# A change to a kernel

A Trainium2 kernel in Tile for eight cores. Each change is traced through the code before it is run; then its result is given, and at the end why.

## The inputs

From the reference program:

~~~python
kernel_name = 'mk_vit_tower_d1_tok_img2048_r4_c12fca'
~~~

The reference program's inputs, by name, type and shape, before any split over the cores:

~~~text
x: bfloat16 [8, 256, 64, 2]
L0_tok_log_dt: bfloat16 [256]
L0_tok_B_ri: bfloat16 [256, 64, 2]
L0_tok_inv_A_real: bfloat16 [256, 64]
L0_tok_A_imag: bfloat16 [256, 64]
L0_attn_w_in: bfloat16 [2048, 512]
L0_attn_w_param: bfloat16 [2064, 512]
L0_attn_w_out: bfloat16 [512, 1024]
L0_ffn_Wr: bfloat16 [32, 512]
L0_ffn_br: bfloat16 [32]
L0_ffn_W1: bfloat16 [32, 256, 512]
L0_ffn_W2: bfloat16 [32, 512, 256]
L0_ffn_Ws1: bfloat16 [512, 512]
L0_ffn_Ws2: bfloat16 [512, 512]
~~~

## The kernel

This version passes the check below.

~~~python
import concourse.bass as bass
import concourse.tile as tile
from concourse import mybir
from concourse.masks import make_identity
from concourse.kernels.custom_comms.mesh import tile_mesh_allgather_device, tile_mesh_alltoall_device
BF = mybir.dt.bfloat16
F32 = mybir.dt.float32
AF = mybir.ActivationFunctionType
ALU = mybir.AluOpType
GROUPS = [list(range(8))]
CORES = ("core_a", "core_b", "hbm")
CT_ = 128
def input_shard_spec():
    return {
        "x": (None, CORES, None, None),
        "L0_tok_log_dt": (CORES,),
        "L0_tok_B_ri": (CORES, None, None),
        "L0_tok_inv_A_real": (CORES, None),
        "L0_tok_A_imag": (CORES, None),
        "L0_ffn_W1": (CORES, None, None),
        "L0_ffn_W2": (CORES, None, None),
    }
def kernel(tc, ins, outs):
    nc = tc.nc
    out = outs[0]
    V, G, S, T = nc.vector, nc.gpsimd, nc.scalar, nc.tensor
    S.preload_act_table_set("natural_log_exp_and_others")
    from contextlib import ExitStack
    with ExitStack() as es:
        cst = es.enter_context(tc.sbuf_pool(name="cst", bufs=1))
        wts = es.enter_context(tc.sbuf_pool(name="wts", bufs=1))
        act = es.enter_context(tc.sbuf_pool(name="act", bufs=1))
        lp = es.enter_context(tc.sbuf_pool(name="lp", bufs=1))
        xgp = es.enter_context(tc.sbuf_pool(name="xgp", bufs=2))
        drp = es.enter_context(tc.tile_pool(name="drp", bufs=2, space=bass.MemoryType.DRAM))
        rlp = es.enter_context(tc.sbuf_pool(name="rlp", bufs=8))
        eatt = ExitStack()
        atw = eatt.enter_context(tc.sbuf_pool(name="atw", bufs=1))
        cx = act.tile([128, 2, 128], BF, name="cx")
        nar = act.tile([16, 2, 64], BF, name="nar")
        nai = act.tile([16, 2, 64], BF, name="nai")
        nb = act.tile([16, 2, 64, 2], BF, name="nb")
        ldt = act.tile([128, 16], BF, name="ldt")
        brb = cst.tile([128, 32], BF, name="brb")
        for a in range(2):
            nc.sync.dma_start(cx[:, a, :], ins["x"][:, a * 16:(a + 1) * 16].rearrange("c h n r -> c h (n r)"))
        nc.gpsimd.dma_start(nai[:], ins["L0_tok_A_imag"].rearrange("(a h) n -> h a n", a=2))
        nc.scalar.dma_start(nar[:], ins["L0_tok_inv_A_real"].rearrange("(a h) n -> h a n", a=2))
        nc.scalar.dma_start(nb[:], ins["L0_tok_B_ri"].rearrange("(a h) n r -> h a n r", a=2))
        for a in range(2):
            nc.gpsimd.dma_start(ldt[a * 64:(a + 1) * 64, :],
                                ins["L0_tok_log_dt"][a * 16:(a + 1) * 16].unsqueeze(0).to_broadcast([64, 16]))
        nc.scalar.dma_start(brb[:], ins["L0_ffn_br"][:].unsqueeze(0).to_broadcast([128, 32]))
        w_inT = atw.tile([128, 4, 2048], BF, name="w_inT")
        wbc = atw.tile([128, 4, 2, 1024], BF, name="wbc")
        wdt = atw.tile([128, 4, 16], BF, name="wdt")
        w_outT = atw.tile([128, 8, 512], BF, name="w_outT")
        wrT = wts.tile([128, 4, 32], BF, name="wrT")
        w1T = wts.tile([128, 4, 1024], BF, name="w1T")
        w2T = wts.tile([128, 2, 2048], BF, name="w2T")
        ws1T = wts.tile([128, 4, 512], BF, name="ws1T")
        ws2T = wts.tile([128, 4, 512], BF, name="ws2T")
        ident = cst.tile([128, 128], BF, name="ident")
        make_identity(nc, ident[:])
        identf = cst.tile([16, 16], F32, name="identf")
        V.tensor_copy(identf[:], ident[:16, :16])
        epsb = cst.tile([128, 1], F32, name="epsb")
        V.memset(epsb[:], 1.0e-5)
        onesd = cst.tile([128, 128], BF, name="onesd")
        V.memset(onesd[:], 1.0 / 512.0)
        selS = cst.tile([72, 8], BF, name="selS")
        V.memset(selS[:], 0.0)
        for k in range(3):
            V.tensor_copy(selS[32 * k:32 * k + 8, :], ident[32 * k:32 * k + 8, 32 * k:32 * k + 8])
        cmask = cst.tile([128, 2, 64], BF, name="cmask")
        V.memset(cmask[:], 0.0)
        for par in range(2):
            rows = slice(64 * par, 64 * par + 64)
            G.affine_select(out=cmask[rows], in_=cmask[rows], pattern=[[1, 2], [2, 64]], compare_op=ALU.is_ge,
                            fill=1.0e30, base=-par, channel_multiplier=-2)
        hT = act.tile([128, 8, 4, 32], BF, name="hT")
        PE, PL = mybir.EngineType.PE, mybir.EngineType.Pool
        with tc.sbuf_pool(name="tk", bufs=1) as tk, tc.psum_pool(name="tkp", bufs=1) as tkp, \
                tc.manual_schedule(engines={PL}):
            w_parT = tk.tile([128, 4, 2064], BF, name="w_parT")
            nc.sync.dma_start_transpose(w_parT[:], ins["L0_attn_w_param"][:, :])
            nc.sync.dma_start_transpose(w_inT[:], ins["L0_attn_w_in"][:, :])
            pT = tkp.tile([128, 320], BF, name="pT")
            for i, src in enumerate((nar[:].rearrange("h a n -> h (a n)"), nai[:].rearrange("h a n -> h (a n)"),
                                     nb[:, :, :, 0].rearrange("h a n -> h (a n)"),
                                     nb[:, :, :, 1].rearrange("h a n -> h (a n)"))):
                T.transpose(pT[:, i * 16:(i + 1) * 16], src, ident[:16, :16])
            cxv = cx[:].rearrange("p a (n r) -> p (a n) r", r=2)
            for r in range(2):
                T.transpose(pT[:, 64 + 128 * r:192 + 128 * r], cxv[:, :, r], ident[:])
            prm = tk.tile([128, 4, 16], F32, name="prm")
            V.tensor_copy(prm[:].rearrange("p a h -> p (a h)"), pT[:, 0:64])
            dt = tk.tile([128, 16], F32, name="dt")
            ex = tk.tile([128, 16], F32, name="ex")
            S.activation(dt[:], ldt[:], AF.Exp)
            S.activation(ex[:], prm[:, 0, :], AF.Exp)
            cc = tk.tile([128, 2, 8, 16], BF, name="cc")
            cn = tk.tile([128, 2, 8, 16], BF, name="cn")
            S.copy(cc[:, 0].rearrange("p c h -> p (c h)"), pT[:, 64:192])
            S.mul(cc[:, 1].rearrange("p c h -> p (c h)"), pT[:, 192:320], -1.0)
            S.mul(cn[:, 0].rearrange("p c h -> p (c h)"), pT[:, 192:320], -1.0)
            S.mul(cn[:, 1].rearrange("p c h -> p (c h)"), pT[:, 64:192], -1.0)
            def t16(n):
                return tk.tile([128, 16], F32, name=n)
            u, v, u2, v2, p_, pp, den, rr, q_ = (t16(n) for n in ("u", "v", "u2", "v2", "p_", "pp", "den", "rr", "q_"))
            stt = V.scalar_tensor_tensor
            stt(u[:], ex[:], -0.5, dt[:], op0=ALU.mult, op1=ALU.mult)
            stt(v[:], prm[:, 1, :], 0.5, dt[:], op0=ALU.mult, op1=ALU.mult)
            V.tensor_mul(v2[:], v[:], v[:])
            V.tensor_scalar(p_[:], u[:], -1.0, 1.0, op0=ALU.mult, op1=ALU.add)
            V.tensor_mul(pp[:], p_[:], p_[:])
            V.tensor_add(den[:], pp[:], v2[:])
            V.reciprocal(rr[:], den[:])
            V.tensor_mul(u2[:], u[:], u[:])
            V.tensor_add(q_[:], u2[:], v2[:])
            V.tensor_scalar(q_[:], q_[:], -1.0, 1.0, op0=ALU.mult, op1=ALU.add)
            DP = [tk.tile([128, 2, 16], F32, name="dp%d" % k) for k in range(9)]
            V.tensor_mul(DP[0][:, 0, :], q_[:], rr[:])
            stt(DP[0][:, 1, :], v[:], 2.0, rr[:], op0=ALU.mult, op1=ALU.mult)
            for k in range(1, 9):
                sq = tk.tile([128, 2, 16], F32, name="sq%d" % k)
                P = DP[k - 1]
                V.tensor_mul(sq[:], P[:], P[:])
                stt(DP[k][:, 1, :], P[:, 0, :], 2.0, P[:, 1, :], op0=ALU.mult, op1=ALU.mult)
                V.tensor_sub(DP[k][:, 0, :], sq[:, 0, :], sq[:, 1, :])
            sw, psw, vsw, ga, gb_ = (t16(n) for n in ("sw", "psw", "vsw", "ga", "gb_"))
            GP = tk.tile([128, 2, 4, 16], F32, name="GP")
            stt(sw[:], dt[:], 2.0, rr[:], op0=ALU.mult, op1=ALU.mult)
            G.tensor_mul(psw[:], p_[:], sw[:])
            G.tensor_mul(vsw[:], v[:], sw[:])
            G.tensor_mul(ga[:], prm[:, 2, :], psw[:])
            G.tensor_mul(gb_[:], prm[:, 3, :], vsw[:])
            G.tensor_sub(GP[:, 0, 0, :], ga[:], gb_[:])
            G.tensor_mul(ga[:], prm[:, 2, :], vsw[:])
            G.tensor_mul(gb_[:], prm[:, 3, :], psw[:])
            G.tensor_add(GP[:, 1, 0, :], ga[:], gb_[:])
            QF = tk.tile([128, 2, 16, 16], F32, name="QF")
            QB = tk.tile([128, 2, 128, 16], BF, name="QB")
            V.memset(QF[:, 0, 0, :], 1.0)
            V.memset(QF[:, 1, 0, :], 0.0)
            for k in range(7):
                m = 1 << k
                big = m >= 32
                Q, dty = (QB, BF) if big else (QF, F32)
                if big:
                    d = tk.tile([128, 2, 16], BF, name="db%d" % k)
                    V.tensor_copy(d[:], DP[k][:])
                else:
                    d = DP[k]
                if m == 16:
                    V.tensor_copy(QB[:, :, 0:16, :], QF[:])
                out_ = QF if m < 16 else QB
                t1 = tk.tile([128, 2, m, 16], dty, name="qa%d" % k)
                t2 = tk.tile([128, 2, m, 16], dty, name="qb%d" % k)
                dre = d[:, 0, :].unsqueeze(1).unsqueeze(1).to_broadcast([128, 2, m, 16])
                dim = d[:, 1, :].unsqueeze(1).to_broadcast([128, m, 16])
                V.tensor_mul(t1[:], Q[:, :, 0:m, :], dre)
                V.tensor_mul(t2[:, 0, :, :], Q[:, 1, 0:m, :], dim)
                V.tensor_mul(t2[:, 1, :, :], Q[:, 0, 0:m, :], dim)
                V.tensor_sub(out_[:, 0, m:2 * m, :], t1[:, 0], t2[:, 0])
                V.tensor_add(out_[:, 1, m:2 * m, :], t1[:, 1], t2[:, 1])
            for i in range(2):
                m = 1 << i
                d = DP[7 + i]
                g1 = tk.tile([128, 2, m, 16], F32, name="g1%d" % i)
                g2 = tk.tile([128, 2, m, 16], F32, name="g2%d" % i)
                G.tensor_mul(g1[:], GP[:, :, 0:m, :], d[:, 0, :].unsqueeze(1).unsqueeze(1).to_broadcast([128, 2, m, 16]))
                G.tensor_mul(g2[:, 0], GP[:, 1, 0:m, :], d[:, 1, :].unsqueeze(1).to_broadcast([128, m, 16]))
                G.tensor_mul(g2[:, 1], GP[:, 0, 0:m, :], d[:, 1, :].unsqueeze(1).to_broadcast([128, m, 16]))
                G.tensor_sub(GP[:, 0, m:2 * m, :], g1[:, 0], g2[:, 0])
                G.tensor_add(GP[:, 1, m:2 * m, :], g1[:, 1], g2[:, 1])
            GN = tk.tile([128, 2, 4, 16], BF, name="GN")
            G.tensor_copy(GN[:], GP[:])
            CP = tk.tile([128, 2, 4, 8, 16], BF, name="CP")
            c1 = tk.tile([128, 2, 4, 8, 16], BF, name="c1")
            c2 = tk.tile([128, 2, 4, 8, 16], BF, name="c2")
            for r in range(2):
                G.tensor_mul(c1[:, r], GN[:, 0].unsqueeze(2).to_broadcast([128, 4, 8, 16]),
                             cc[:, r].unsqueeze(1).to_broadcast([128, 4, 8, 16]))
                G.tensor_mul(c2[:, r], GN[:, 1].unsqueeze(2).to_broadcast([128, 4, 8, 16]),
                             cn[:, r].unsqueeze(1).to_broadcast([128, 4, 8, 16]))
            G.tensor_add(CP[:], c1[:], c2[:])
            for k in range(4):
                wv = w_parT[:, k, :].rearrange("p (h j) -> p h j", j=129)
                for b in range(2):
                    S.copy(wbc[:, k, b, :].rearrange("p (h d) -> p h d", d=64), wv[:, :, 1 + 64 * b:65 + 64 * b])
                S.copy(wdt[:, k, :], wv[:, :, 0])
            send1 = tk.tile([128, 8, 4, 32], BF, name="send1")
            pks = [tkp.tile([128, 16, 4, 8], F32, name="pk%d" % hh) for hh in range(2)]
            for h in range(16):
                for r in range(2):
                    for hh in range(2):
                        rows = slice(hh * 64, hh * 64 + 64)
                        T.matmul(pks[hh][:, h, :, :], QB[rows, r, :, h], CP[rows, r, :, :, h], start=(r == 0), stop=(r == 1))
            for hh in range(2):
                (V.tensor_copy if hh == 0 else S.copy)(
                    send1[:, :, :, hh * 16:(hh + 1) * 16].rearrange("p c a h -> p c a h"),
                    pks[hh][:].rearrange("p h a c -> p c a h"))
            tile_mesh_alltoall_device(tc, hT[:].rearrange("p r a h -> p r (a h)"),
                                      send1[:].rearrange("p c a h -> p c (a h)"), replica_groups=GROUPS)
        nc.sync.dma_start_transpose(w_outT[:], ins["L0_attn_w_out"][:, :])
        nc.sync.dma_start_transpose(wrT[:], ins["L0_ffn_Wr"][:, :])
        nc.sync.dma_start_transpose(ws1T[:], ins["L0_ffn_Ws1"][:, :])
        nc.sync.dma_start_transpose(w1T[:], ins["L0_ffn_W1"].rearrange("e m d -> (e m) d"))
        nc.sync.dma_start_transpose(w2T[:], ins["L0_ffn_W2"].rearrange("e d m -> (e d) m"))
        nc.sync.dma_start_transpose(ws2T[:], ins["L0_ffn_Ws2"][:, :])
        h2b = act.tile([128, 4, 256], BF, name="h2b")
        hs = act.tile([128, 4, 256], BF, name="hs")
        xs = act.tile([128, 2, 4 * CT_], BF, name="xs")
        zero = act.tile([8, 256], F32, name="zero")
        V.memset(zero[:], 0.0)
        ps_ = es.enter_context(tc.psum_pool(name="psm", bufs=1))
        psa = es.enter_context(tc.psum_pool(name="psa", bufs=2))
        at = eatt.enter_context(tc.sbuf_pool(name="at", bufs=2))
        atl = eatt.enter_context(tc.sbuf_pool(name="atl", bufs=4))
        def pt_a(shape, dt=F32, i=0):
            return ps_.tile(shape, dt, name="pa%d" % i, tag="pa%d" % i)
        def pt_b(shape, dt=F32):
            return psa.tile(shape, dt, name="pb", tag="pb")
        def pt_c(i, shape, dt=F32):
            return ps_.tile(shape, dt, name="pc%d" % i, tag="pc%d" % i)
        st_ = [dict() for _ in range(2)]
        def ln1(ch):
            d_ = st_[ch]
            hv = d_["hv"] = hT[:, 4 * ch:4 * ch + 4, :, :].rearrange("p r a h -> p a r h")
            st = pt_c(ch, [128, 2, 128])
            cen = at.tile([128, 4, 128], F32, name="cen1")
            sq = at.tile([128, 4, 128], BF, name="sqr1")
            rstd = at.tile([128, 128], F32, name="rstd1")
            for a in range(4):
                T.matmul(st[:, 0, :], onesd[:], hv[:, a], start=(a == 0), stop=(a == 3))
            for a in range(4):
                V.tensor_tensor(cen[:, a, :].rearrange("p (r h) -> p r h", r=4), hv[:, a],
                                st[:, 0, :].rearrange("p (r h) -> p r h", r=4), op=ALU.subtract)
            S.activation(sq[:], cen[:], AF.Square)
            yield
            for a in range(4):
                T.matmul(st[:, 1, :], onesd[:], sq[:, a, :], start=(a == 0), stop=(a == 3))
            S.activation(rstd[:], st[:, 1, :], AF.Ln, bias=epsb[:])
            S.activation(rstd[:], rstd[:], AF.Exp, scale=-0.5)
            xn1 = d_["xn1"] = at.tile([128, 4, 128], BF, name="xn1")
            V.tensor_mul(xn1[:], cen[:], rstd[:].unsqueeze(1).to_broadcast([128, 4, 128]))
            yield
            pd = pt_c(2 + ch, [128, 16])
            for k in range(4):
                T.matmul(pd[:], xn1[:, k, :], wdt[:, k, :], start=(k == 0), stop=(k == 3))
            ab = at.tile([128, 16], F32, name="ab")
            sp = at.tile([128, 16], F32, name="sp")
            spz = d_["spz"] = at.tile([8, 256], F32, name="spz")
            S.activation(ab[:], pd[:], AF.Abs)
            S.activation(ab[:], ab[:], AF.Exp, scale=-1.0)
            S.activation(ab[:], ab[:], AF.Ln, bias=1.0)
            V.scalar_tensor_tensor(sp[:], pd[:], 0.0, ab[:], op0=ALU.max, op1=ALU.add)
            nc.gpsimd.dma_start(spz[:].rearrange("z (t h) -> z t h", h=16), sp[:])
        def proj(ch):
            d_ = st_[ch]
            xn1 = d_["xn1"]
            XT = d_["XT"] = at.tile([128, 128, 8], BF, name="XT")
            BT = d_["BT"] = at.tile([128, 128, 8], BF, name="BT")
            CT = d_["CT"] = at.tile([128, 128, 8], BF, name="CT")
            CS = d_["CS"] = at.tile([128, 128, 8], BF, name="CS")
            SR = d_["SR"] = at.tile([128, 128, 8], BF, name="SR")
            Xp = d_["Xp"] = at.tile([128, 16, 64], BF, name="Xp")
            dst_ = {"x": XT, "r": SR, "b": BT, "c": CT}
            turn = -1
            for nm, g in (("r", 0), ("b", 0), ("r", 1), ("b", 1), ("c", 0), ("c", 1), ("x", 0), ("x", 1)):
                dst = dst_[nm]
                if True:
                    turn += 1
                    if ch == 0 and turn % 4 >= 2:
                        pp = pt_b([128, 4, 128])
                    else:
                        pp = pt_a([128, 4, 128], i=turn % 2)
                    for q in range(4):
                        o = (4 * g + q) * 128
                        for k in range(4):
                            if nm == "x":
                                w = w_inT[:, k, o:o + 128]
                            elif nm == "r":
                                w = w_inT[:, k, 1024 + o:1152 + o]
                            else:
                                w = wbc[:, k, 0 if nm == "b" else 1, o:o + 128]
                            T.matmul(pp[:, q, :], w, xn1[:, k, :], start=(k == 0), stop=(k == 3))
                    dv = dst[:, :, 4 * g:4 * g + 4].rearrange("p t h -> p h t")
                    if nm == "r":
                        e1 = at.tile([128, 4, 128], F32, name="e1")
                        S.activation(e1[:], pp[:], AF.Exp, scale=-1.0)
                        S.activation(e1[:], e1[:], AF.Ln, bias=1.0)
                        S.activation(e1[:], e1[:], AF.Exp, scale=-1.0)
                        V.tensor_tensor(dv, pp[:], e1[:], op=ALU.mult)
                    elif g == 0:
                        V.tensor_copy(dv, pp[:])
                    else:
                        S.copy(dv, pp[:])
                if (nm, g) == ("c", 1):
                    G.tensor_copy(CS[0:64], CT[64:128])
                    G.tensor_copy(CS[64:128], CT[0:64])
                yield
            XTf = XT[:].rearrange("p t h -> p (t h)")
            pxt = pt_c(3, [128, 16, 64], BF) if ch == 0 else pt_a([128, 16, 64], BF)
            for zt in range(16):
                for par in range(2):
                    rows = slice(64 * par, 64 * par + 64)
                    T.transpose(pxt[rows, zt, :], XTf[rows, zt * 64:(zt + 1) * 64], ident[rows, rows])
            V.tensor_copy(Xp[:], pxt[:])
        def decay(ch):
            d_ = st_[ch]
            spz = d_["spz"]
            Ss = at.tile([8, 256], F32, name="Ss")
            S3 = d_["S3"] = at.tile([72, 256], BF, name="S3")
            r1 = at.tile([8, 256], F32, name="r1")
            r2 = at.tile([8, 256], F32, name="r2")
            r1b = at.tile([8, 256], BF, name="r1b")
            Scol = d_["Scol"] = at.tile([128, 2, 8], F32, name="Scol")
            G.memset(S3[:], 0.0)
            V.tensor_tensor_scan(Ss[:], spz[:], zero[:], 0.0, op0=ALU.add, op1=ALU.add)
            V.tensor_copy(S3[0:8, :], Ss[:])
            V.tensor_sub(r1[:], Ss[:], S3[0:8, :])
            V.tensor_copy(S3[32:40, :], r1[:])
            V.tensor_copy(r1b[:], r1[:])
            V.tensor_sub(r2[:], r1[:], r1b[:])
            V.tensor_copy(S3[64:72, :], r2[:])
            psc = pt_c(2 + ch, [128, 2, 8])
            Sv = Ss[:].rearrange("z (j q par) -> z j q par", j=2, par=2)
            for j in range(2):
                for par in range(2):
                    T.matmul(psc[64 * par:64 * par + 64, j, :], Sv[:, j, :, par], identf[:8, :8], start=True, stop=True)
            V.tensor_copy(Scol[:], psc[:])
            CM = d_["CM"] = at.tile([128, 8, 2, 128], F32, name="CM")
            cm = cmask[:].rearrange("p a q -> p (a q)").unsqueeze(1).to_broadcast([128, 8, 128])
            for b in range(2):
                G.tensor_tensor(CM[:, :, b], cm, Scol[:, b].unsqueeze(2).to_broadcast([128, 8, 128]), op=ALU.subtract)
        def ssd(ch):
            d_ = st_[ch]
            BT, CT, CS, SR, Xp, S3, Scol, CM = (d_[k] for k in ("BT", "CT", "CS", "SR", "Xp", "S3", "Scol", "CM"))
            S3v = S3[:].rearrange("z (j q par) -> z j par q", j=2, par=2)
            Bf, Cf, Csf = (t_[:].rearrange("p t h -> p (t h)") for t_ in (BT, CT, CS))
            yT = d_["yT"] = d_["XT"]
            yf = yT[:].rearrange("p t h -> p (t h)")
            srf = SR[:].rearrange("p t h -> p (t h)")
            py = {}
            Ls, scs = {}, {}
            def spread(zp):
                pl = pt_b([128, 2, 2, 128])
                L = Ls[zp] = atl.tile([128, 2, 3, 128], BF, name="L")
                D = atl.tile([128, 2, 2, 128], F32, name="D")
                for i in range(2):
                    z = 2 * zp + i
                    T.matmul(pl[:, i], selS[:, z:z + 1].to_broadcast([72, 128]), S3v, start=True, stop=True)
                V.tensor_tensor(D[:], pl[:], CM[:, 2 * zp:2 * zp + 2], op=ALU.add)
                for i in range(2):
                    z = 2 * zp + i
                    S.activation(L[:, i, 2], pl[:, i, 1], AF.Exp, scale=-1.0, bias=Scol[:, 0, z:z + 1])
                S.activation(L[:, :, 0:2], D[:], AF.Exp, scale=-1.0)
            def scores(zp):
                for i, z in enumerate((2 * zp, 2 * zp + 1)):
                    sp_ = pt_c(i, [128, 3, 2, 64])
                    q = z * 128
                    for c0, c1, blks in ((0, 64, slice(0, 3, 2)), (64, 128, 1)):
                        for pi in range(2):
                            for pj in range(2):
                                rows = slice(64 * pj, 64 * pj + 64)
                                C_ = Cf if pi == pj else Csf
                                T.matmul(sp_[rows, blks, pi, :], Bf[rows, q + c0:q + c1], C_[rows, q + c0:q + 128],
                                         start=True, stop=True)
                    sc = scs[z] = atl.tile([128, 3, 2, 64], BF, name="sc")
                    V.tensor_mul(sc[:], sp_[:], Ls[zp][:, i].rearrange("p b (r q) -> p b r q", r=2))
            def apply(zp):
                zq = zp // 2
                if zp % 2 == 0:
                    py[zq] = pt_c(2 + zq, [128, 4, 128])
                for z in (2 * zp, 2 * zp + 1):
                    sc = scs.pop(z)
                    for par in range(2):
                        o = py[zq][64 * par:64 * par + 64, z % 4, :]
                        T.matmul(o[:, 0:64], Xp[:, 2 * z, :], sc[:, 0, par, :], start=True, stop=True)
                        T.matmul(o[:, 64:128], Xp[:, 2 * z, :], sc[:, 2, par, :], start=True, stop=False)
                        T.matmul(o[:, 64:128], Xp[:, 2 * z + 1, :], sc[:, 1, par, :], start=False, stop=True)
                if zp % 2 == 1:
                    V.tensor_mul(yf[:, zq * 512:(zq + 1) * 512], py[zq][:].rearrange("p z i -> p (z i)"),
                                 srf[:, zq * 512:(zq + 1) * 512])
            spread(0)
            yield
            for zp in range(4):
                scores(zp)
                yield
                if zp < 3:
                    spread(zp + 1)
                    yield
                apply(zp)
                yield
        def outproj(ch):
            d_ = st_[ch]
            yT = d_["yT"]
            tok = slice(ch * CT_, (ch + 1) * CT_)
            po = pt_c(2, [128, 4, 128]) if ch == 0 else pt_a([128, 4, 128])
            for d in range(4):
                for f in range(8):
                    T.matmul(po[:, d, :], w_outT[:, f, d * 128:(d + 1) * 128], yT[:, :, f], start=(f == 0), stop=(f == 7))
            h2T = lp.tile([128, 4, 128], F32, name="h2T")
            for d in range(4):
                V.tensor_tensor(h2T[:, d, :].rearrange("p (r h) -> p r h", r=4), po[:, d, :].rearrange("p (r h) -> p r h", r=4),
                                d_["hv"][:, d], op=ALU.add)
            S.copy(h2b[:, :, tok], h2T[:])
            yield
            st = pt_c(3, [128, 2, 128]) if ch == 0 else pt_a([128, 2, 128])
            cen2 = at.tile([128, 4, 128], F32, name="cen1")
            sq2 = at.tile([128, 4, 128], BF, name="sqr1")
            rstd2 = at.tile([128, 128], F32, name="rstd1")
            for a in range(4):
                T.matmul(st[:, 0, :], onesd[:], h2b[:, a, tok], start=(a == 0), stop=(a == 3))
            V.tensor_tensor(cen2[:], h2T[:], st[:, 0, :].unsqueeze(1).to_broadcast([128, 4, 128]), op=ALU.subtract)
            S.activation(sq2[:], cen2[:], AF.Square)
            yield
            for a in range(4):
                T.matmul(st[:, 1, :], onesd[:], sq2[:, a, :], start=(a == 0), stop=(a == 3))
            S.activation(rstd2[:], st[:, 1, :], AF.Ln, bias=epsb[:])
            S.activation(rstd2[:], rstd2[:], AF.Exp, scale=-0.5)
            V.tensor_tensor(xs[:, ch, :].rearrange("p (a t) -> p a t", a=4), cen2[:],
                            rstd2[:].unsqueeze(1).to_broadcast([128, 4, 128]), op=ALU.mult)
            xgs.append(gather_tokens(ch))
        xgs, gbs = [], []
        def gather_tokens(ch):
            xg = xgp.tile([128, 8, 4 * CT_], BF, name="xg")
            tile_mesh_allgather_device(tc, xg[:], xs[:, ch, :], "R p f -> S p R f", replica_groups=GROUPS)
            return xg
        def router(ch):
            pr_ = pt_a([128, 32], i=1)
            for k in range(4):
                T.matmul(pr_[:], xs[:, ch, k * CT_:(k + 1) * CT_], wrT[:, k, :], start=(k == 0), stop=(k == 3))
            lg = lp.tile([128, 32], F32, name="lg")
            sg = lp.tile([128, 32], F32, name="sg")
            V.tensor_tensor(lg[:], pr_[:], brb[:], op=ALU.add)
            S.activation(lg[:], lg[:], AF.Exp, scale=-1.0)
            V.tensor_scalar_add(lg[:], lg[:], 1.0)
            V.reciprocal(sg[:], lg[:])
            sgp = sg[:].rearrange("p (g a b) -> p g a b", a=2, b=2)
            hi = lp.tile([128, 8, 2], F32, name="hi")
            lo = lp.tile([128, 8, 2], F32, name="lo")
            gw = lp.tile([128, 12], F32, name="gw")
            mk = lp.tile([128, 34], F32, name="mk")
            m1, m2, m3, v8, gm, w8 = (lp.tile([128, 8], F32, name=n) for n in ("m1", "m2", "m3", "v8", "gm", "w8"))
            gr = lp.tile([128, 12], F32, name="gr")
            er = lp.tile([128, 34], F32, name="er")
            wt = lp.tile([128, 32], F32, name="wt")
            ws = lp.tile([128, 1], F32, name="ws")
            gt_ = lp.tile([128, 32], BF, name="gt_")
            G.memset(gw[:], -7.0)
            G.memset(mk[:], -7.0)
            V.tensor_tensor(hi[:], sgp[:, :, :, 0], sgp[:, :, :, 1], op=ALU.max)
            V.tensor_tensor(lo[:], sgp[:, :, :, 0], sgp[:, :, :, 1], op=ALU.min)
            V.tensor_tensor(m1[:], hi[:, :, 0], hi[:, :, 1], op=ALU.max)
            V.tensor_tensor(m2[:], hi[:, :, 0], hi[:, :, 1], op=ALU.min)
            V.tensor_tensor(m3[:], lo[:, :, 0], lo[:, :, 1], op=ALU.max)
            V.tensor_tensor(m2[:], m2[:], m3[:], op=ALU.max)
            V.tensor_tensor(gw[:, 0:8], m1[:], m2[:], op=ALU.add)
            V.max(v8[:], gw[:])
            V.memset(v8[:, 4:8], -7.0)
            V.match_replace(gr[:], v8[:], gw[:], -3.0)
            V.tensor_single_scalar(gm[:], gr[:, 0:8], -2.0, op=ALU.is_lt)
            V.tensor_tensor(mk[:, 0:32].rearrange("p (g e) -> p g e", e=4), sg[:].rearrange("p (g e) -> p g e", e=4),
                            gm[:].unsqueeze(2).to_broadcast([128, 8, 4]), op=ALU.mult)
            V.max(w8[:], mk[:])
            V.memset(w8[:, 6:8], -7.0)
            V.match_replace(er[:], w8[:], mk[:], -3.0)
            V.scalar_tensor_tensor(wt[:], er[:, 0:32], -2.0, sg[:], op0=ALU.is_lt, op1=ALU.mult)
            V.reduce_sum(ws[:], wt[:], axis=mybir.AxisListType.X)
            V.tensor_scalar_add(ws[:], ws[:], 1.0e-20)
            V.reciprocal(ws[:], ws[:])
            V.tensor_scalar(gt_[:], wt[:], ws[:], 2.5, op0=ALU.mult, op1=ALU.mult)
            yield
            gs = lp.tile([4, 8, CT_], BF, name="gs")
            pg = pt_a([4, 8, CT_], BF, i=1)
            for r in range(8):
                T.transpose(pg[:, r, :], gt_[:, 4 * r:4 * r + 4], ident[:])
            V.tensor_copy(gs[:], pg[:])
            gd = drp.tile([4, 8, CT_], BF, name="gd")
            tile_mesh_alltoall_device(tc, gd[:], gs[:], replica_groups=GROUPS)
            gb = [xgp.tile([128, 8, CT_], BF, name="gb%d" % e) for e in range(4)]
            for e in range(4):
                nc.sync.dma_start(gb[e][:].rearrange("p r t -> p (r t)"),
                                  gd[e].rearrange("r t -> (r t)").unsqueeze(0).to_broadcast([128, 8 * CT_]))
            gbs.append(gb)
        base = [lp.tile([CT_, 512], F32, name="base%d" % ch) for ch in range(2)]
        def shared_expert(ch):
            tok = slice(ch * CT_, (ch + 1) * CT_)
            for m in range(4):
                ps = pt_a([128, CT_], i=m % 2)
                for k in range(4):
                    T.matmul(ps[:], ws1T[:, k, m * 128:(m + 1) * 128], xs[:, ch, k * CT_:(k + 1) * CT_],
                             start=(k == 0), stop=(k == 3))
                rl = lp.tile([128, CT_], BF, name="rls%d" % m)
                S.activation(rl[:], ps[:], AF.Relu)
                V.tensor_mul(hs[:, m, tok], rl[:], rl[:])
            yield
            pf = pt_c(2, [CT_, 512]) if ch == 0 else pt_a([CT_, 512])
            for d in range(4):
                pfd = pf[:, d * 128:(d + 1) * 128]
                for m in range(4):
                    T.matmul(pfd, hs[:, m, tok], ws2T[:, m, d * 128:(d + 1) * 128], start=(m == 0), stop=False)
                T.matmul(pfd, h2b[:, d, tok], ident[:], start=False, stop=True)
            S.copy(base[ch][:], pf[:])
        def run(*gens):
            for g in gens:
                next(g, None)
        rls, hxs = {}, {}
        def unit(n):
            return n // 16, (n // 8) % 2, (n // 2) % 4, n % 2
        def up(n, bank=None):
            ch, q, e, m = unit(n)
            ps = pt_b([128, 4, CT_]) if bank is None else pt_c(bank, [128, 4, CT_])
            for k in range(4):
                T.matmul(ps[:], w1T[:, k, e * 256 + m * 128:e * 256 + (m + 1) * 128],
                         xgs[ch][:, 4 * q:4 * q + 4, k * CT_:(k + 1) * CT_], start=(k == 0), stop=(k == 3))
            rls[n] = rlp.tile([128, 4, CT_], BF, name="rl")
            S.activation(rls[n][:], ps[:], AF.Relu)
        l0, l1, p0, p1, z0, z1, o0, o1, r0, r1, s0, s1 = (
            f(ch) for f in (ln1, proj, ssd, outproj, router, shared_expert) for ch in range(2))
        eo = es.enter_context(ExitStack())
        eo.enter_context(tc.manual_schedule(engines={PE, PL}))
        run(l0, l1, l0, l1, l0, p0, l1, p0, p0, p0, p0)
        decay(0)
        run(p0, p0, p0, z0, p1, p0)
        decay(1)
        run(z0, p1, z0, z0, z0, p1, z0, z0, z0, p1, z0, z0, z0, p1, z0)
        run(p1, o0, p1, p1, o0, z1, p1, z1, o0, z1, z1, z1, z1, r0, z1, z1, s0, z1, z1, z1)
        up(0)
        run(z1)
        up(1)
        run(o1)
        up(2)
        run(r0)
        up(3)
        run(o1)
        up(4)
        up(5)
        run(o1)
        eatt.close()
        hxp = es.enter_context(tc.sbuf_pool(name="hx", bufs=18))
        mo = es.enter_context(tc.sbuf_pool(name="mo", bufs=3))
        sn = es.enter_context(tc.sbuf_pool(name="sn", bufs=1))
        def gate(n):
            ch, q, e, m = unit(n)
            rl = rls.pop(n)
            rg = mo.tile([128, 4, CT_], BF, name="rg")
            V.tensor_mul(rg[:], rl[:], gbs[ch][e][:, 4 * q:4 * q + 4, :])
            hxs[n] = hxp.tile([128, 4, CT_], BF, name="hx")
            V.tensor_mul(hxs[n][:], rg[:], rl[:])
        sd0 = sn.tile([CT_, 8, 512], BF, name="sd0")
        pos = {}
        def down(n):
            ch, q, e, m = unit(n)
            if n % 8 == 0:
                pos[q] = [pt_c(r, [CT_, 512]) for r in range(4)]
            for r in range(4):
                T.matmul(pos[q][r][:], hxs[n][:, r, :], w2T[:, m, e * 512:(e + 1) * 512],
                         start=(n % 8 == 0), stop=(n % 8 == 7))
            if n % 8 == 7:
                for r in range(4):
                    (V.tensor_copy if r % 2 == 0 else S.copy)(sd0[:, 4 * q + r, :], pos[q][r][:])
        def exchange(sd, w, i):
            rv = sn.tile([CT_, 8, w], BF, name="rv%d" % i)
            tile_mesh_alltoall_device(tc, rv[:], sd[:], replica_groups=GROUPS, stream="rv%d" % i)
            return rv
        def combine(ch, rv, c0, w, i, on_pe=False):
            cols = slice(c0, c0 + w)
            fo = sn.tile([CT_, w], BF, name="fo%d" % i)
            if on_pe:
                pf = pt_a([CT_, w])
                for r in range(8):
                    T.matmul(pf[:], ident[:], rv[:, r, :], start=(r == 0), stop=(r == 7))
                V.tensor_tensor(fo[:], pf[:], base[ch][:, cols], op=ALU.add)
            else:
                s4 = sn.tile([CT_, 4, w], BF, name="s4_%d" % i)
                s2 = sn.tile([CT_, 2, w], BF, name="s2_%d" % i)
                s1 = sn.tile([CT_, w], F32, name="s1_%d" % i)
                V.tensor_tensor(s4[:], rv[:, 0:4, :], rv[:, 4:8, :], op=ALU.add)
                V.tensor_tensor(s2[:], s4[:, 0:2, :], s4[:, 2:4, :], op=ALU.add)
                V.tensor_tensor(s1[:], s2[:, 0, :], s2[:, 1, :], op=ALU.add)
                V.tensor_tensor(fo[:], s1[:], base[ch][:, cols], op=ALU.add)
            fg = sn.tile([CT_, 8, w], BF, name="fg%d" % i)
            tile_mesh_allgather_device(tc, fg[:], fo[:], "R p f -> S p R f", replica_groups=GROUPS, stream="fg%d" % i)
            nc.sync.dma_start(out[:, ch * CT_:(ch + 1) * CT_, cols].rearrange("c t d -> t c d"), fg[:])
        run(s0)
        up(6)
        gate(0)
        gate(1)
        run(r1)
        up(7)
        gate(2)
        gate(3)
        down(0)
        down(1)
        up(8)
        up(9)
        for n in (4, 5, 6):
            gate(n)
            down(n - 2)
            up(n + 6)
        for n in range(7, 26):
            gate(n)
            up(n + 6)
            if n - 2 < 16:
                down(n - 2)
            if n in (9, 13):
                run(s1)
            if n == 11:
                run(r1)
            if n == 17:
                rv0 = exchange(sd0, 512, 0)
        for n in range(26, 32):
            gate(n)
            if n == 26:
                combine(0, rv0, 0, 512, 0)
        eo.close()
        eo.enter_context(tc.manual_schedule(engines={PE, PL}))
        last = None
        for i, (c0, w) in enumerate(((0, 256), (256, 128), (384, 128))):
            sd = sn.tile([CT_, 8, w], BF, name="sdh%d" % i)
            for r in range(8):
                po = pt_c(r % 4, [CT_, w])
                for n in range(8):
                    e, m = n // 2, n % 2
                    T.matmul(po[:], hxs[16 + 8 * (r // 4) + n][:, r % 4, :], w2T[:, m, e * 512 + c0:e * 512 + c0 + w],
                             start=(n == 0), stop=(n == 7))
                S.copy(sd[:, r, :], po[:])
            rv = exchange(sd, w, 1 + i)
            if last:
                combine(*last)
            last = (1, rv, c0, w, 1 + i)
        combine(*last, on_pe=True)
~~~

## The check

Each version is built for the chip and then run in the instruction-level simulator with its race detector on. The run must end, and the outputs must be finite and agree with the reference within bounds. A version can fail by a data race, a semaphore race, a deadlock, NaN or inf, wrong values, a read of memory that it has not written, or a refusal by the build. The simulator fills memory that was never written with NaN and refuses most reads of bytes that still belong to an earlier tile. Tile gives a tile its slot at its first write; tiles of one tag take their slots in the order in which the code first writes them, while other ready work may be reordered; a deadlock over slots is found when the kernel is built.

## Change 1, to the kernel above

~~~diff
--- before.py
+++ after.py
@@ -72,12 +72,6 @@
         V.memset(selS[:], 0.0)
         for k in range(3):
             V.tensor_copy(selS[32 * k:32 * k + 8, :], ident[32 * k:32 * k + 8, 32 * k:32 * k + 8])
-        cmask = cst.tile([128, 2, 64], BF, name="cmask")
-        V.memset(cmask[:], 0.0)
-        for par in range(2):
-            rows = slice(64 * par, 64 * par + 64)
-            G.affine_select(out=cmask[rows], in_=cmask[rows], pattern=[[1, 2], [2, 64]], compare_op=ALU.is_ge,
-                            fill=1.0e30, base=-par, channel_multiplier=-2)
         hT = act.tile([128, 8, 4, 32], BF, name="hT")
         PE, PL = mybir.EngineType.PE, mybir.EngineType.Pool
         with tc.sbuf_pool(name="tk", bufs=1) as tk, tc.psum_pool(name="tkp", bufs=1) as tkp, \
@@ -298,8 +292,8 @@
                     else:
                         S.copy(dv, pp[:])
                 if (nm, g) == ("c", 1):
-                    G.tensor_copy(CS[0:64], CT[64:128])
-                    G.tensor_copy(CS[64:128], CT[0:64])
+                    V.tensor_copy(CS[0:64], CT[64:128])
+                    V.tensor_copy(CS[64:128], CT[0:64])
                 yield
             XTf = XT[:].rearrange("p t h -> p (t h)")
             pxt = pt_c(3, [128, 16, 64], BF) if ch == 0 else pt_a([128, 16, 64], BF)
@@ -330,14 +324,10 @@
             for j in range(2):
                 for par in range(2):
                     T.matmul(psc[64 * par:64 * par + 64, j, :], Sv[:, j, :, par], identf[:8, :8], start=True, stop=True)
-            V.tensor_copy(Scol[:], psc[:])
-            CM = d_["CM"] = at.tile([128, 8, 2, 128], F32, name="CM")
-            cm = cmask[:].rearrange("p a q -> p (a q)").unsqueeze(1).to_broadcast([128, 8, 128])
-            for b in range(2):
-                G.tensor_tensor(CM[:, :, b], cm, Scol[:, b].unsqueeze(2).to_broadcast([128, 8, 128]), op=ALU.subtract)
+            V.tensor_scalar_mul(Scol[:], psc[:], -1.0)
         def ssd(ch):
             d_ = st_[ch]
-            BT, CT, CS, SR, Xp, S3, Scol, CM = (d_[k] for k in ("BT", "CT", "CS", "SR", "Xp", "S3", "Scol", "CM"))
+            BT, CT, CS, SR, Xp, S3, Scol = (d_[k] for k in ("BT", "CT", "CS", "SR", "Xp", "S3", "Scol"))
             S3v = S3[:].rearrange("z (j q par) -> z j par q", j=2, par=2)
             Bf, Cf, Csf = (t_[:].rearrange("p t h -> p (t h)") for t_ in (BT, CT, CS))
             yT = d_["yT"] = d_["XT"]
@@ -348,15 +338,19 @@
             def spread(zp):
                 pl = pt_b([128, 2, 2, 128])
                 L = Ls[zp] = atl.tile([128, 2, 3, 128], BF, name="L")
-                D = atl.tile([128, 2, 2, 128], F32, name="D")
+                D = at.tile([128, 2, 3, 128], F32, name="D")
                 for i in range(2):
                     z = 2 * zp + i
                     T.matmul(pl[:, i], selS[:, z:z + 1].to_broadcast([72, 128]), S3v, start=True, stop=True)
-                V.tensor_tensor(D[:], pl[:], CM[:, 2 * zp:2 * zp + 2], op=ALU.add)
                 for i in range(2):
                     z = 2 * zp + i
-                    S.activation(L[:, i, 2], pl[:, i, 1], AF.Exp, scale=-1.0, bias=Scol[:, 0, z:z + 1])
-                S.activation(L[:, :, 0:2], D[:], AF.Exp, scale=-1.0)
+                    S.activation(D[:, i, 0:3:2], pl[:, i], AF.Relu, bias=Scol[:, 0, z:z + 1])
+                    S.activation(D[:, i, 1], pl[:, i, 1], AF.Relu, bias=Scol[:, 1, z:z + 1])
+                S.activation(L[:], D[:], AF.Exp, scale=-1.0)
+                for par in range(2):
+                    d = L[64 * par:64 * par + 64, :, 0:2, :]
+                    G.affine_select(out=d, in_=d, pattern=[[0, 2], [0, 2], [1, 2], [2, 64]], compare_op=ALU.is_ge,
+                                    fill=0.0, base=-par, channel_multiplier=-2)
             def scores(zp):
                 for i, z in enumerate((2 * zp, 2 * zp + 1)):
                     sp_ = pt_c(i, [128, 3, 2, 64])
~~~

### Trace

1. The hunks in order.
 - Hunk 1 removes `cmask` (cst pool) with its V memset and two Pool `affine_select` calls.
 - Hunk 2 moves the two `CS` half copies from Pool to Vector.
 - Hunk 3 makes `Scol` the negative of `psc` and removes `CM` (at pool) with its two Pool subtractions.
 - Hunk 4 drops `CM` from the tuple unpacked in `ssd`.
 - Hunk 5 rewrites `spread`: `D` goes from atl (4 slots, [128,2,2,128]) to at (2 slots, [128,2,3,128]). Scalar now writes `D` from `pl` with Relu, one Exp writes all of `L`, and Pool masks blocks 0 and 1 of `L` in place.

2. Names. `cmask` was used only to form `cm` in `decay`, and `CM` only in `spread`; both uses are gone. `Scol` is read only in `spread`. The schedule calls `decay(0)` before the first `z0`, and `decay(1)` before the first `z1`, so the key `Scol` exists and is written first. `S3`, `XT` and the others keep their writers.

3. The `CS` copies. `V.tensor_copy(CS[0:64], CT[64:128])` has one bf16 SBUF input at partition 64 and its output at 0. There is only one tensor input, so the two-input quadrant hazard in the Trainium skill's VectorE page does not arise: `is_A` needs two SBUF inputs. Both halves of `CT` are written by the ("c",0) and ("c",1) evacuations before these lines, V for g=0 and S for g=1; the dependence from S to V is tracked. `CS` is whole after the two copies, and its readers are the `scores` matmuls, reached later.

4. Does the sign work? Old: block 0 = exp(-(pl_j0 - Scol0)), block 1 = exp(-(pl_j1 - Scol1)), block 2 = exp(-pl_j1 + Scol0). New, with Scol' = -Scol: `D[:, i, 0:3:2]` receives relu(pl[:, i] + Scol'0). The slice 0:3:2 picks blocks 0 and 2, shape [128,2,128], and `pl[:, i]` is [128,2,128] in order j=0, j=1. So block 0 = relu(pl_j0 - Scol0) and block 2 = relu(pl_j1 - Scol0). `D[:, i, 1]` = relu(pl_j1 - Scol1). Then `L` = exp(-D). All three blocks line up.

5. Can Relu change a kept value? `spz` is softplus, never negative, so the scan `Ss` rises with the token. For a kept pair, target not before source, the difference is at least zero, apart from the rounding of the three-term `S3` split. Relu removes only such residue. Block 2 has targets in the second half and sources in the first half, so every pair is causal and needs no mask. For a rejected pair the difference is at most zero up to rounding, Relu gives about 0 and Exp gives about 1. This is finite, and the mask must clear it. There is no overflow, unlike an unclamped exponent.

6. Does the mask clear the right cells? `d = L[64*par:64*par+64, :, 0:2, :]` has free sizes 2, 2, 128. The pattern `[[0,2],[0,2],[1,2],[2,64]]` covers 2·2·2·64 = 512 elements, the same count. The last 128 run as (par, q), since `S3v` is `"z j par q"` and `Sv` puts source parity in partition halves. The value is -par - 2p + a + 2q, the same expression that the removed `cmask` used, base and multiplier included.
 Trial: par=0, p=0, a=0, q=0 gives 0, kept. par=1, p=0, a=0, q=0 gives -1, cleared: source token 1, target 0. par=1, p=63, a=1, q=63 gives 0, kept. Middle: par=0, p=20, a=1, q=19 gives -1, cleared. Source 40 is after target 39, so this is right. The zero coefficients repeat the mask over i and over blocks 0 and 1, both diagonal.

7. Is the operand legal? Pool reads and writes `L`, which is SBUF bf16; PSUM is not touched by Pool. The free access pattern is steps 384, 128, 1, three dims; the pattern has four dims where the operand has three. The removed call had a pattern of the operand's own shape. Whether the builder compares dims or only counts is not in the printed lines, and the Trainium skill does not say; the SBUF page describes an engine operand as a 4-D layout, so four dims fit the encoding. This stays as the residual doubt. In-place use with bf16 also occurred in the removed call.

8. Scalar operands. Input `pl` is fp32 PSUM, output `D` fp32 SBUF, bias `Scol[:, 0, z:z+1]` an fp32 [128,1]. The ScalarE page says that relu is in every table set, so no set change yields garbage. `V.tensor_scalar_mul(Scol[:], psc[:], -1.0)` has one PSUM input, legal.

9. Unwritten bytes. Per i, blocks 0, 2 and then 1 of `D` are written; i runs over 0 and 1, so all 768 elements exist before `S.activation(L[:], D[:], ...)`. `L` is then whole before Pool reads it. `scores` reads `Ls[zp][:, i]` after both `affine_select` calls in code, so Tile orders Exp, then Pool, then the Vector multiply. The two Pool calls touch disjoint partitions 0–63 and 64–127, and each core reads its own partitions, so the Pool same-engine warning is not met.

10. PSUM banks. `pl` is 2·2·128·4 = 2048 bytes, one bank, in tag `pb` with two slots. Its readers are now Scalar alone; Vector no longer reads it. The release waits for the four Relu reads, all in the same `spread`.

11. Slots and Pool order. Pool and PE keep program order under `manual_schedule`.
 First trip: `spread(0)` of z0 takes D slot 0; its last reader is the Exp in the same call. Second trip takes slot 1; the third needs slot 0, whose readers precede it. The last trip, zp=3, is the same. The steps of z1, which come after those of z0, add no longer life.
 `L` has four slots; one channel holds at most two at once, zp and zp+1, and z1 starts only after z0 has passed its `scores(3)`, so the need stays within four.

12. Could Pool block in order? Each `affine_select` waits on Exp, Relu and the `pl` matmuls, all earlier in code. The gather of channel 0 is issued by the third `o0`, between z1 steps; its data comes from earlier code too. `decay(1)`'s `G.memset(S3[:], 0.0)` sits behind z0's first mask, whose inputs come from `decay(0)`. No wait points forward, so no cycle forms.

13. Space. Gone: atl `D` 4·2048, `CM` 2·8192, `cmask` 256. Added: at `D` 2·3072 = 6144 bytes. The total falls.

14. Weighing. Signs, blocks, mask and life of slots agree with the old results. The riskiest new access is Pool's in-place rewrite of `L` between Exp and the `scores` multiply; it is closed by `V.tensor_mul(sc[:], sp_[:], Ls[zp][:, i]...)` reading the same tile later in code. What remains is the build's view of a four-dim pattern on a three-dim operand. A pass is expected.

Verdict before the run: it passes the check (chance of passing: 88 in 100).

### Result

The version passed the check.

## Why change 1 passed

A near version produced NaN or inf:

~~~text
concourse.bass_interp.WorkerFailure: Worker process crashed during simulation: 1 (exit code 1), 2 (exit code 1), 3 (exit code 1), 4 (exit code 1), 5 (exit code 1), 6 (exit code 1), 7 (exit code 1), 8 (exit code 1)
Worker 1 raised bass_rust.NonfiniteError: dt.float32@pb_713_set:[[512, 128], [1, 256]]_acted has 2 nonfinite elements, 0.006103515625%
(The other workers' errors are in this exception's `raised`, and on stderr.)
~~~

From that version to this one:

~~~diff
--- before.py
+++ after.py
@@ -325,5 +325,5 @@
                 for par in range(2):
                     T.matmul(psc[64 * par:64 * par + 64, j, :], Sv[:, j, :, par], identf[:8, :8], start=True, stop=True)
-            V.tensor_copy(Scol[:], psc[:])
+            V.tensor_scalar_mul(Scol[:], psc[:], -1.0)
         def ssd(ch):
             d_ = st_[ch]
@@ -339,4 +339,5 @@
                 pl = pt_b([128, 2, 2, 128])
                 L = Ls[zp] = atl.tile([128, 2, 3, 128], BF, name="L")
+                D = at.tile([128, 2, 3, 128], F32, name="D")
                 for i in range(2):
                     z = 2 * zp + i
@@ -344,6 +345,7 @@
                 for i in range(2):
                     z = 2 * zp + i
-                    S.activation(L[:, i, 0:3:2], pl[:, i], AF.Exp, scale=-1.0, bias=Scol[:, 0, z:z + 1])
-                    S.activation(L[:, i, 1], pl[:, i, 1], AF.Exp, scale=-1.0, bias=Scol[:, 1, z:z + 1])
+                    S.activation(D[:, i, 0:3:2], pl[:, i], AF.Relu, bias=Scol[:, 0, z:z + 1])
+                    S.activation(D[:, i, 1], pl[:, i, 1], AF.Relu, bias=Scol[:, 1, z:z + 1])
+                S.activation(L[:], D[:], AF.Exp, scale=-1.0)
                 for par in range(2):
                     d = L[64 * par:64 * par + 64, :, 0:2, :]
~~~

The mask now comes after the exponential. `fill=0.0` in `G.affine_select` can clear a rejected pair, but nothing clears it before `AF.Exp` runs.

For a rejected pair the source token is later than the target. `pl` minus the decay sum is then negative, and `scale=-1.0` would turn it into a growing positive exponent. The removed kernel was protected by `cmask`: its `1.0e30` entered through `CM` into `D` before the Exp.

Here `S.activation(D[:, i, 0:3:2], pl[:, i], AF.Relu, ...)` and its block 1 twin clamp that difference at zero, so `L` is at most 1. Kept pairs are non-negative apart from rounding, and block 2 is always causal, so Relu changes nothing that counts.

The near version applied Exp straight to `pl` with a positive `Scol`. Its message names a `pb` tile read as 128 partitions by 256 columns: 2 of 32768 elements, 0.0061%. That shape is the `pl[:, i]` call, not the 128-column block 1 call. The elements likely lie in block 0.

The deciding rule comes from the message: the simulator stops at a non-finite activation result, before any later mask. No chip run of the near version is shown.

The trace in hindsight. The forecast was right. Step 5 decided it: it saw that a rejected pair gives Relu about 0 and Exp about 1, "unlike an unclamped exponent", which is the near version's fault. Only step 1 miscounts, listing five hunks where the diff has four, since its hunks 3 and 4 are one.

The pass settles step 7's doubt: the build takes the four-dim pattern on the three-dim operand. Until then that step rested on unseen builder behaviour. Recounted: 512 elements per mask call, 768 elements of `D`, 6144 bytes added, and twelve `z0` calls before `z1` starts, so the four `L` slots suffice.

To carry over. When a mask is moved from before an exponential to after it, check that the exponent of every rejected element is bounded before the Exp runs, since a later select does not stop an infinity from being produced.
